# A change to a kernel

A Trainium2 kernel in raw Bass. Each change is traced through the code before it is run; then its result is given, and at the end why.

## The inputs

The reference program's inputs, by name, type and shape:

~~~text
L0_attn_x: float32 [8, 512, 128]
L0_attn_time_decay: float32 [128]
L0_attn_time_first: float32 [128]
L0_attn_W_tm: float32 [128, 384]
L0_attn_g1: float32 [128]
L0_attn_b1: float32 [128]
L0_attn_tmk: float32 [1, 1, 128]
L0_attn_tmv: float32 [1, 1, 128]
L0_attn_tmr: float32 [1, 1, 128]
L0_attn_W_cm: float32 [128, 512]
L0_attn_W_cp: float32 [512, 128]
L0_attn_g2: float32 [128]
L0_attn_b2: float32 [128]
L0_attn_cmk: float32 [1, 1, 128]
L0_attn_cmr: float32 [1, 1, 128]
L0_ffn_Wr: float32 [128, 8]
L0_ffn_br: float32 [8]
L0_ffn_W_up: float32 [4, 128, 341]
L0_ffn_b_up: float32 [4, 341]
L0_ffn_W_down: float32 [8, 341, 128]
L0_ffn_b_down: float32 [8, 128]
~~~

## The kernel

This version passes the check below. Parts that the changes do not touch are left out, as marked.

~~~python
from contextlib import ExitStack
import concourse.bass as bass
from concourse import mybir
ALU = mybir.AluOpType
ACT = mybir.ActivationFunctionType
F32 = mybir.dt.float32
F16 = mybir.dt.float16
BF16 = mybir.dt.bfloat16
I32 = mybir.dt.int32
U32 = mybir.dt.uint32
AX = mybir.AxisListType
PARAMS = ["time_decay", "time_first", "g1", "b1", "tmk", "tmv", "tmr", "g2", "b2", "cmk", "cmr"]
MIXES = ["tmk", "tmv", "tmr", "cmk"]
def rwkv_plus_expert_choice(nc, x, chan_cols, chan_rows, W_tm, W_cm, W_cp, Wr, br, W_up, b_up_t, W_down, b_down, out):
    B, T, C = x.shape
    E = Wr.shape[1]
    NGRP, _, F = W_up.shape
    EG = E // NGRP
    P = 128
    assert C == P and T == 4 * P and E == B and EG == 2
    Q = T // P
    NTOK = B * T
    NF = B * Q
    KTOP = NTOK // E
    NG = KTOP // P
    FJ = [min(P, F - P * j) for j in range((F + P - 1) // P)]
    NJ = W_cm.shape[1] // C
    TP = T + 2
    ROW = C + E
    PAIRS = B // 2
    LN_EPS, WKV_EPS, NEG_INF = 1e-5, 1e-8, -1e38
    LO, HI = 32, KTOP // 32
    TINY, SCALE = 2.0 ** -126, 2.0 ** 100
    EXP_STEPS = (64, 32, 16, 8, 4, 2, 1)
    MAN_BITS = 23
    TURN_STEPS = 7
    assert len(EXP_STEPS) == 7 and 1 + TURN_STEPS * (PAIRS - 1) + 1 == MAN_BITS
    CH = P // E
    W = NTOK // CH
    xn_rows = nc.dram_tensor("xn_rows", [NTOK, ROW], F32, kind="Internal").ap()
    y_base = nc.dram_tensor("y_base", [NTOK, C], F32, kind="Internal").ap()
    x_v = x.rearrange("b (q p) c -> b p q c", q=Q)
    out_v = out.rearrange("b (q p) c -> b p q c", q=Q)
    base_v = y_base.rearrange("(b q p) c -> b p q c", p=P, q=Q)
    rows_v = xn_rows.rearrange("(f p) c -> p f c", p=P)
    ctx = ExitStack()
    with ctx:
        def sb(name, shape, dt=F32):
            return ctx.enter_context(nc.sbuf_tensor(name, shape, dt))
        def pb(name, shape, dt=F32):
            return ctx.enter_context(nc.psum_tensor(name, shape, dt))
        def sem(name):
            return ctx.enter_context(nc.semaphore(name))
        xtok = sb("xtok", [P, B, T])
        htok = sb("htok", [P, B, T])
        xT = sb("xT", [P, B, TP])
        kd = sb("kd", [P, B, T])
        st = sb("st", [P, B, TP])
        vb = sb("vb", [P, B, T])
        rb = sb("rb", [P, B, T])
        ca = sb("ca", [P, B, T])
        cb = sb("cb", [P, B, T])
# ... lines 63 to 65 left out
        negw = sb("negw", [P, 1])
        col = {n: par[:, i:i + 1] for i, n in enumerate(PARAMS)}
# ... lines 68 to 127 left out
        moe = [pb("moe0", [P, T]), pb("moe1", [P, T])]
# ... lines 129 to 164 left out
        r_ready = sem("r_ready")
# ... lines 166 to 168 left out
        relu_ready = sem("relu_ready")
        abexp_ready = sem("abexp_ready")
        s_ready = sem("s_ready")
        lns_ready = sem("lns_ready")
        e_ready = sem("e_ready")
# ... lines 174 to 202 left out
        yo_added = sem("yo_added")
# ... lines 204 to 209 left out
        kk_ready = sem("kk_ready")
        sq_ready = sem("sq_ready")
        dve_sq_ready = sem("dve_sq_ready")
        vv_psum = sem("vv_psum")
        x2_ready = sem("x2_ready")
        x2tok_psum = sem("x2tok_psum")
        base_loaded = [sem("base_loaded0"), sem("base_loaded1")]
        res_ready = sem("res_ready")
        out_stored = sem("out_stored")
        loads = [(par[:, :], chan_cols), (wtm[:, :], W_tm),
                 (mixrow[:, :, :], chan_rows.rearrange("(o n) c -> o n c", o=1).broadcast_to([P, len(MIXES), C])),
                 (wr[:, :], Wr), (brc[:, :], br.rearrange("(e o) -> e o", o=1)),
                 (wcm[:, :], W_cm)]
        late = [(wcp[:, :, :], W_cp.rearrange("(j k) c -> k j c", j=NJ)),
                (wup[:, :, :], W_up.rearrange("g h f -> h g f"))]
        for j, fj in enumerate(FJ):
            late.append((bup[0:fj, :, j], b_up_t[P * j:P * j + fj, :]))
            late.append((wdn[0:fj, :, j, :], W_down[:, P * j:P * j + fj, :].rearrange("e f c -> f e c")))
        late.append((wdn[FJ[-1]:FJ[-1] + 1, :, len(FJ) - 1, :], b_down.rearrange("(o e) c -> o e c", o=1)))
        N_LOADS, N_LATE = 16 * len(loads), 16 * len(late)
        parts = [(0, 1), (2, 3, 4), (5, 6, 7)]
        rs_part = {b: n + 1 for n, mine in enumerate(parts) for b in mine}
        ORDER = [("ln", 0), ("ln", 1), ("ln", 2), ("ln", 3), ("eexp", 0), ("eexp", 1), ("eexp", 2), ("fetch", 0),
                 ("eexp", 3), ("widen", 0), ("fetch", 1), ("gates", 0), ("narrow", 0), ("widen", 1),
                 ("gates", 1), ("fetch", 2), ("narrow", 1), ("gates", 2), ("widen", 2), ("gates", 3),
                 ("fetch", 3), ("narrow", 2), ("x1tok", 0), ("widen", 3), ("fetch", 4), ("narrow", 3),
                 ("x1tok", 1), ("widen", 4), ("xn2T", 0), ("rr", 0), ("fetch", 5), ("narrow", 4), ("up", 0),
                 ("squares", 0), ("x1tok", 2), ("widen", 5), ("xn2T", 1), ("rr", 1), ("fetch", 6), ("narrow", 5),
                 ("up", 1), ("squares", 1), ("x1tok", 3), ("down", 0), ("widen", 6), ("fetch", 7), ("narrow", 6),
                 ("up", 2), ("squares", 2), ("down", 1), ("xn2T", 2), ("rr", 2), ("widen", 7), ("up", 3),
                 ("squares", 3), ("down", 2), ("narrow", 7), ("up", 4), ("squares", 4), ("down", 3), ("xn2T", 3),
                 ("rr", 3), ("up", 5), ("squares", 5), ("down", 4), ("up", 6), ("squares", 6), ("down", 5),
                 ("x2tok", 0), ("x2tok", 1), ("up", 7), ("squares", 7), ("x2tok", 2), ("down", 6), ("x2tok", 3),
                 ("x2tok", 4), ("x2tok", 5), ("down", 7), ("x2tok", 6), ("x2tok", 7)]
        SPLIT_FROM = 5
        tp_turn = {}
        for kind, n in ORDER:
            for b in (2 * n, 2 * n + 1) if kind in ("x1tok", "xn2T") else (n,) if kind == "fetch" else ():
                tp_turn[kind, b] = len(tp_turn)
        act_squares = [(b, j) for b in range(B) for j in range(NJ) if b < SPLIT_FROM or j % 2 == 0]
        dve_squares = [(b, j) for b in range(B) for j in range(NJ) if (b, j) not in act_squares]
        def position(b):
            return (0 if b < 2 else len(EXP_STEPS) + 1 + TURN_STEPS * (b // 2 - 1)) + 3 * (b % 2)
        def rsqrt(engine, link, k, part):
            y, t, u = rs[:, 0:k, part], nt[:, 0:k, part], va[:, 0:k, part]
            link(engine.tensor_scalar(y.bitcast(I32), u.bitcast(I32), -0.5, float(0x5F3759DF), ALU.mult, ALU.add))
            for _ in range(3):
                link(engine.tensor_tensor(t, y, y, ALU.mult))
                link(engine.tensor_tensor(t, t, u, ALU.mult))
                link(engine.tensor_scalar(t, t, -0.5, 1.5, ALU.mult, ALU.add))
                link(engine.tensor_tensor(y, y, t, ALU.mult))
        block = ctx.enter_context(nc.Block())
        @block.sync
        def _(sp):
            def tiles(t, b):
                return t[:, b, :].rearrange("p (q c) -> p q c", q=Q)
            for b in range(B):
                sp.dma_start(tiles(xtok, b), x_v[b, :, :, :]).then_inc(x_loaded[b], 16)
            with nc.allow_non_contiguous_dma(reason="a few hundred bias values"):
                for dst, src in late:
                    sp.dma_start(dst, src).then_inc(late_loaded, 16)
            sp.dma_start(y_base.rearrange("(a n) c -> a (n c)", a=16),
                         x.rearrange("b (h t) c -> (b h) (t c)", h=2)).then_inc(base_copied, 16)
            with sp.Fori(0, PAIRS) as i:
                sp.wait_ge(xn_ready, i * 2 + 2)
                sp.dma_start(rows_v[:, bass.ts(i, 2 * Q), 0:C],
                             htok[:, bass.ts(i, 2), :].rearrange("p b (q c) -> p (b q) c", q=Q)).then_inc(rows_stored, 16)
            sp.wait_ge(prob_ready, 1)
            sp.dma_start(rows_v[:, :, C:ROW], prob[:, :, :]).then_inc(probs_stored, 16)
            sp.wait_ge(yo_added, E)
            for s in range(2):
                sp.dma_start(tiles(xtok, s), base_v[s, :, :, :]).then_inc(base_loaded[s], 16)
            with sp.Fori(1, PAIRS) as i:
                for s in range(2):
                    sp.wait_ge(base_loaded[s], i * 16)
                    sp.dma_start(tiles(xtok, i * 2 + s), base_v[i * 2 + s, :, :, :]).then_inc(base_loaded[s], 16)
            with sp.Fori(0, B) as b:
                sp.wait_ge(res_ready, b + 1)
                sp.dma_start(out_v[b, :, :, :], tiles(xtok, b)).then_inc(out_stored, 16)
            sp.wait_ge(out_stored, 16 * B)
            sp.wait_ge(rows_stored, 16 * PAIRS)
            sp.wait_ge(probs_stored, 16)
        @block.gpsimd
        def _(pool):
            n = [0]
            def link(ins):
                n[0] += 1
                ins.then_inc(pool_step, 1)
                pool.wait_ge(pool_step, n[0])
            g = nc.gpsimd
            g.memset(st[:, :, 0:1], NEG_INF)
# ... lines 301 to 316 left out
            for k, mine in enumerate(parts):
                pool.wait_ge(mv_ready, k + 1)
                part = slice(mine[0] * Q, (mine[-1] + 1) * Q)
                g.tensor_scalar(va[:, 0, part], mv[:, part, 1], 1.0, LN_EPS, ALU.mult, ALU.add)
# ... lines 321 to 323 left out
                g.tensor_scalar(nb[:, part], nb[:, part], -1.0, 0.0, ALU.mult, ALU.add).then_inc(rs_ready, 1)
            pool.wait_ge(w_loaded, N_LOADS)
            g.tensor_scalar(om[:, :], par[:, :], -1.0, 1.0, ALU.mult, ALU.add)
            g.tensor_scalar(negw[:, :], col["time_decay"], -1.0, 0.0, ALU.mult, ALU.add)
            g.tensor_scalar(wrow[:, :], wrow[:, :], col["time_decay"], None, ALU.mult)
# ... lines 329 to 331 left out
            pool.sem_inc(weights_ready, 1)
            pool.wait_ge(xp_ready, 1)
            pool.wait_ge(rows_stored, 16 * PAIRS)
            for b in range(B):
                link(g.tensor_scalar(htok[:, b, :], xT[:, b, 0:T], omc["tmr"], None, ALU.mult))
                pool.wait_ge(r_copied, b + 1)
                g.tensor_tensor(rb[:, b, :], rb[:, b, :], htok[:, b, :], ALU.add).then_inc(r_ready, 1)
            pool.wait_ge(probs_stored, 16)
            pool.wait_ge(base_copied, 16)
            pool.wait_ge(idx_ready, 1)
            def gather(e):
                for k in range(NG):
                    g.indirect_dma_start(out=gath[:, e, k, :], out_offset=None, in_=xn_rows[:, :],
                                         in_offset=bass.IndirectOffsetOnAxis(ap=idx[:, e * NG + k:e * NG + k + 1], axis=0),
                                         ).then_inc(gathered[e], 16)
            def scatter(e):
                s = e % 2
                pool.wait_ge(yo_ready, e + 1)
                for k in range(NG):
                    g.indirect_dma_start(out=y_base[:, :],
                                         out_offset=bass.IndirectOffsetOnAxis(ap=idx[:, e * NG + k:e * NG + k + 1], axis=0),
                                         in_=yo[:, s, k, :], in_offset=None, compute_op=ALU.add).then_inc(scattered[s], 16)
            def landed(e):
                pool.wait_ge(scattered[e % 2], 16 * NG * (e // 2 + 1))
                pool.sem_inc(yo_added, 1)
            ahead = 4
            gather(0)
            gather(1)
            pool.wait_ge(idx_ready, 2)
            link(g.memset(mid[:, :, len(FJ) - 1, :], 1.0))
            pool.sem_inc(mid_ones, 1)
# ... lines 363 to 365 left out
                if e:
                    landed(e - 1)
                scatter(e)
                if e + ahead < E:
                    gather(e + ahead)
            landed(E - 1)
        @block.scalar
        def _(act):
            a = nc.scalar
            for dst, src in loads:
                act.dma_start(dst, src).then_inc(w_loaded, 16)
            a.preload_act_table_set("natural_log_exp_and_others")
            for b in range(B + 1):
                if b < B:
                    act.wait_ge(xT_psum, b + 1)
                    a.copy(xT[:, b, 1:T + 1], tp[b % 2][:, :]).then_inc(xT_ready, 1)
                if b == 0:
                    act.wait_ge(w_loaded, N_LOADS)
                else:
                    act.wait_ge(lgT_psum, b)
                    a.activation(rb[0:E, b - 1, :], mm[(b - 1) % 2][0:E, :], ACT.Identity, bias=brc[:, 0:1]).then_inc(lgT_ready, 1)
            def h_token_major(b):
                act.wait_ge(rs_ready, rs_part[b])
                act.wait_ge(x_loaded[b], 16)
                for q in range(Q):
                    f = b * Q + q
                    last = a.activation(vb[:, b, P * q:P * q + P], xtok[:, b, P * q:P * q + P], ACT.Identity,
                                        bias=nb[:, f:f + 1], scale=rs[:, 1, f:f + 1])
                last.then_inc(h_ready, 1)
            h_token_major(0)
            act.wait_ge(lmax_ready, 1)
            a.activation(prob[:, :, :], prob[:, :, :], ACT.Exp).then_inc(lexp_ready, 1)
            def h_channel_major(b):
                act.wait_ge(hT_psum, b + 1)
                a.activation(ca[:, b, :], tp[b == 1][:, :], ACT.Identity, bias=col["b1"], scale=col["g1"]).then_inc(hT_ready, 1)
            def copy_r(b):
                act.wait_ge(r_psum, b + 1)
                a.copy(rb[:, b, :], kvr_ps[b % 2][2][:, :]).then_inc(r_copied, 1)
            def abexp(i):
                act.wait_ge(ab_ready, i + 1)
                act.wait_ge(r_psum, 2 * i + 2)
                a.activation(ca[:, 2 * i:2 * i + 2, :], kd[:, 2 * i:2 * i + 2, :], ACT.Relu, bias=negw[:, 0:1])
                a.activation(cb[:, 2 * i:2 * i + 2, :], kd[:, 2 * i:2 * i + 2, :], ACT.Relu, bias=col["time_decay"],
                             scale=-1.0).then_inc(relu_ready, 1)
                act.wait_ge(relu_ready, i + 1)
                a.activation(ca[:, 2 * i:2 * i + 2, :], ca[:, 2 * i:2 * i + 2, :], ACT.Exp, scale=-1.0)
                a.activation(cb[:, 2 * i:2 * i + 2, :], cb[:, 2 * i:2 * i + 2, :], ACT.Exp, scale=-1.0).then_inc(abexp_ready, 1)
            h_channel_major(0)
            h_token_major(1)
            h_channel_major(1)
            for i in range(PAIRS):
# ... lines 417 to 421 left out
                abexp(i)
            def ln(i):
                act.wait_ge(s_ready, 2 * i + 2)
                a.activation(st[:, 2 * i:2 * i + 2, 0:T], st[:, 2 * i:2 * i + 2, 0:T], ACT.Ln,
                             bias=weps[:, 0:1]).then_inc(lns_ready, 1)
            def eexp(i):
                act.wait_ge(e_ready, i + 1)
                a.activation(ca[:, 2 * i:2 * i + 2, :], ca[:, 2 * i:2 * i + 2, :], ACT.Exp, scale=-1.0)
                a.activation(cb[:, 2 * i:2 * i + 2, :], cb[:, 2 * i:2 * i + 2, :], ACT.Exp).then_inc(eexp_ready, 1)
            def gates(i):
                act.wait_ge(e_ready, i + 1)
                if i == 0:
                    act.wait_ge(r_ready, B)
                a.activation(kd[:, 2 * i:2 * i + 2, :], kd[:, 2 * i:2 * i + 2, :], ACT.Sigmoid, bias=col["time_first"])
                a.activation(rb[:, 2 * i:2 * i + 2, :], rb[:, 2 * i:2 * i + 2, :], ACT.Sigmoid).then_inc(gates_ready, 1)
            def fetch(e):
                n = tp_turn["fetch", e]
                act.wait_ge(tp_filled, n + 1)
                if e == 0:
                    act.wait_ge(idx_psum, 2)
                a.copy(xg[:, e % 2, :], tp[n % 2][:, :]).then_inc(tp_copied, 1)
            def widen(e):
                if e == 0:
                    act.wait_ge(mid_ones, 1)
                    act.wait_ge(late_loaded, N_LATE)
                for j, fj in enumerate(FJ):
                    act.wait_ge(up_psum, e * len(FJ) + (j + 1))
                    a.activation(mid[0:fj, e % 2, j, :], moe[j % 2][0:fj, :], ACT.Silu,
                                 bias=bup[0:fj, e // EG, j:j + 1]).then_inc(mid_ready, 1)
            def narrow(e):
                act.wait_ge(down_psum, e + 1)
                if e >= 2:
                    act.wait_ge(yo_added, e - 1)
                for k in range(NG):
                    last = a.activation(yo[:, e % 2, k, :], moe[1][:, C * k:C * k + C], ACT.Copy,
                                        scale=gath[:, e, k, C + e:C + e + 1])
                last.then_inc(yo_ready, 1)
            def x1tok(i):
                for b in (2 * i, 2 * i + 1):
                    n = tp_turn["x1tok", b]
                    act.wait_ge(tp_filled, n + 1)
                    a.copy(ca[:, b, :], tp[n % 2][:, :]).then_inc(tp_copied, 1)
            def xn2T(i):
                for b in (2 * i, 2 * i + 1):
                    n = tp_turn["xn2T", b]
                    act.wait_ge(tp_filled, n + 1)
                    a.activation(rb[:, b, :], tp[n % 2][:, :], ACT.Identity, bias=col["b2"], scale=col["g2"])\
                        .then_inc(tp_copied, 1)
            def rr(i):
                act.wait_ge(z_ready, i + 1)
                a.activation(cb[:, 2 * i:2 * i + 2, :], cb[:, 2 * i:2 * i + 2, :], ACT.Sigmoid).then_inc(rr_ready, 1)
            def squares(b):
                for j in range(NJ):
                    if (b, j) not in act_squares:
                        continue
                    n, z = act_squares.index((b, j)), rel[:, b % 2, j, :]
                    act.wait_ge(kk_ready, b * NJ + (j + 1))
                    a.activation(z, z, ACT.Relu).then_inc(act_step, 1)
                    act.wait_ge(act_step, n + 1)
                    a.activation(z, z, ACT.Square).then_inc(sq_ready, 1)
            for kind, n in ORDER:
                {"ln": ln, "eexp": eexp, "gates": gates, "fetch": fetch, "widen": widen, "narrow": narrow, "x1tok": x1tok, "xn2T": xn2T, "rr": rr,
                 "squares": squares}.get(kind, lambda n: None)(n)
        @block.vector
        def _(dve):
            v = nc.vector
            steps = [0]
            per = [0, 0]
            def link(ins):
                per[0] += 1
                ins.then_inc(dve_step, 1)
                dve.wait_ge(dve_step, per[1] + (steps[0] + per[0]))
            def turn(i, size):
                steps[0] += per[0] if not isinstance(per[1], int) or per[1] == 0 else 0
                per[0], per[1] = 0, i * size
            def turned(size, turns):
                assert per[0] == size, (per[0], size)
                steps[0] += size * turns
                per[0], per[1] = 0, 0
            def statistics(t, b):
                for q in range(Q):
                    last = v.bn_stats(stats[:, b * Q + q, :], t[:, b, P * q:P * q + P])
                return last
            def aggregate(b):
                for q in range(Q):
                    last = v.bn_aggr(mv[:, b * Q + q, :], stats[:, b * Q + q, :])
                return last
            def normalise(dst, src, b, k):
                for q in range(Q):
                    f = b * Q + q
                    last = v.tensor_scalar(dst[:, b, P * q:P * q + P], src[:, b, P * q:P * q + P], mv[:, f, 0:1],
                                           rs[:, k, f:f + 1], ALU.subtract, ALU.mult)
                return last
            for n in range(len(parts) + 1):
# ... lines 516 to 523 left out
                if n >= 1:
                    dve.wait_ge(rs_ready, n)
                    for b in parts[n - 1]:
                        normalise(htok, xtok, b, 0).then_inc(xn_ready, 1)
            def mix(dst, b, name, psum, psum_sem, ready, first=0):
                dve.wait_ge(psum_sem, b + (1 + first))
                v.scalar_tensor_tensor(dst[:, b, :], xT[:, b, 0:T], omc[name], psum[:, :],
                                       ALU.mult, ALU.add).then_inc(ready, 1)
            def coefficients(i):
                d = kd[:, bass.ts(i, 2), :]
                v.tensor_scalar(ca[:, bass.ts(i, 2), :], d, col["time_decay"], 0.0, ALU.subtract, ALU.max)
                v.tensor_scalar(cb[:, bass.ts(i, 2), :], d, col["time_decay"], 0.0, ALU.subtract, ALU.min)\
                    .then_inc(e_ready, 1)
            dve.wait_ge(logits_psum, B)
            link(v.tensor_reduce(rmax[:, :], lg, AX.X, ALU.max))
            v.tensor_tensor(prob[:, :, :], lg, rmax[:, :].unsqueeze(2).broadcast_to([P, NF, E]), ALU.subtract)\
                .then_inc(lmax_ready, 1)
            dve.wait_ge(xT_ready, B)
            v.tensor_copy(xT[:, :, 0:1], xT[:, :, 1:2]).then_inc(xp_ready, 1)
# ... lines 543 to 551 left out
            def reach():
                with nc.allow_low_precision(reason="counts up to 256 are exact in bfloat16"):
                    v.tensor_scalar(hit[:, :], pE[:, :], cand[:, 0:1], 0.0, ALU.is_ge, ALU.add, accum_out=cnt[:, 0:1])\
                        .then_inc(cnt_ready, 1)
            def exponent_step(n):
                dve.wait_ge(count_psum, n + 1)
                h = EXP_STEPS[n] / 2
                if h >= 1:
                    link(v.tensor_scalar(ok[:, :], cps, KTOP - 0.5, 2.0 ** h - 2.0 ** -h, ALU.is_ge, ALU.mult))
                    link(v.scalar_tensor_tensor(cand[:, :], ok[:, :], 2.0 ** -h, cand[:, :], ALU.add, ALU.mult))
                    reach()
            def mantissa_step(n):
                dve.wait_ge(count_psum, n + len(EXP_STEPS) + 1)
                link(v.tensor_scalar(ok[:, :], cps, KTOP - 0.5, 0.5, ALU.is_ge, ALU.subtract))
                link(v.scalar_tensor_tensor(cand[:, :], ok[:, :], delta[:, 0:1], cand[:, :], ALU.mult, ALU.add))
                reach()
                v.tensor_scalar(delta[:, :], delta[:, :], 0.5, None, ALU.mult)
            def running_max(b):
                dve.wait_ge(k_ready, b + 1)
                v.tensor_tensor_scan(st[:, b, 1:T + 1], wrow[:, :], kd[:, b, :], NEG_INF,
                                     ALU.add, ALU.max).then_inc(m_ready, 1)
            def below_max(i):
                dve.wait_ge(m_ready, i * 2 + 2)
                v.tensor_tensor(kd[:, bass.ts(i, 2), :], kd[:, bass.ts(i, 2), :], st[:, bass.ts(i, 2), 0:T], ALU.subtract)\
                    .then_inc(ab_ready, 1)
            def mix_k(b, s):
                mix(kd, b, "tmk", kvr_ps[s][0], k_psum, k_ready)
            def mix_v(b, s):
                mix(vb, b, "tmv", kvr_ps[s][1], v_psum, v_ready)
# ... lines 581 to 618 left out
            def exp_sum(b):
                dve.wait_ge(abexp_ready, b // 2 + 1)
                v.tensor_tensor_scan(st[:, b, 1:T + 1], ca[:, b, :], cb[:, b, :], 1.0, ALU.mult, ALU.add)\
                    .then_inc(s_ready, 1)
# ... lines 623 to 646 left out
            link(v.tensor_copy(lo16[:, :], slot_lo[:, :]))
            dve.wait_ge(rows_stored, 16 * PAIRS)
            dve.wait_ge(h_ready, B)
            dve.wait_ge(r_ready, B)
            def experts_half(t, g):
                return t.rearrange("p (l n) -> p l n", l=2)[:, :, P // 2 * g:P // 2 * (g + 1)]
            def one_hot_hi(g):
                for h in range(HI):
                    last = v.tensor_scalar(experts_half(oh_hi[:, h, :], g), experts_half(hi16[:, :], g), float(h), None,
                                           ALU.is_equal)
                link(last)
                oh = oh_hi.rearrange("p h (l n) -> p h l n", l=2)
                for l in range(2):
                    half = slice(P // 2 * g, P // 2 * (g + 1))
                    v.tensor_tensor(oh[:, :, l, half], oh[:, :, l, half],
                                    centred[:, P * l:P * l + P][:, half].unsqueeze(1).broadcast_to([P, HI, P // 2]), ALU.mult)
            def one_hot_lo(g):
                for l in range(LO):
                    last = v.tensor_scalar(experts_half(oh_lo[:, l, :], g), experts_half(lo16[:, :], g), float(l), None,
                                           ALU.is_equal)
                last.then_inc(onehot_ready, 1)
            def indices(g):
                dve.wait_ge(idx_psum, g + 1)
                f_v = idxf[:, :].rearrange("l (e h) -> l e h", e=E)[:, E // 2 * g:E // 2 * (g + 1), :]
                link(v.tensor_scalar(f_v, idx_ps[:, E // 2 * g:E // 2 * (g + 1), :], float(NTOK // 2), None, ALU.add))
                f_g = idxf[:, :].rearrange("l (n j) -> l n j", j=P // LO)
                half = slice(E * NG // 2 * g, E * NG // 2 * (g + 1))
                for j in range(P // LO):
                    last = v.tensor_copy(idx[LO * j:LO * j + LO, half], f_g[:, half, j])
                last.then_inc(idx_ready, 1)
            one_hot_hi(0)
            one_hot_lo(0)
            one_hot_hi(1)
            exp_sum(2)
            indices(0)
            one_hot_lo(1)
            for b in range(3, B):
                exp_sum(b)
            def above_state(i):
                dve.wait_ge(lns_ready, i + 1)
                link(v.tensor_tensor(kd[:, bass.ts(i, 2), :], kd[:, bass.ts(i, 2), :], st[:, bass.ts(i, 2), 0:T], ALU.subtract))
                coefficients(i)
            above_state(0)
            indices(1)
            with dve.Fori(1, PAIRS) as i:
                turn(i - 1, 1)
                above_state(i)
            turned(1, PAIRS - 1)
            dve.wait_ge(lns_ready, PAIRS)
            link(v.memset(st[:, :, 0:1], 0.0))
            with dve.Fori(0, PAIRS) as i:
                turn(i, 1)
                dve.wait_ge(eexp_ready, i + 1)
                link(v.tensor_tensor(cb[:, bass.ts(i, 2), :], cb[:, bass.ts(i, 2), :], vb[:, bass.ts(i, 2), :], ALU.mult))
                for s in range(2):
                    b = i * 2 + s
                    v.tensor_tensor_scan(st[:, b, 1:T + 1], ca[:, b, :], cb[:, b, :], 0.0, ALU.mult, ALU.add)\
                        .then_inc(aa_ready, 1)
            turned(1, PAIRS)
            def attended(i):
                pr = slice(2 * i, 2 * i + 2)
                dve.wait_ge(gates_ready, i + 1)
                dve.wait_ge(aa_ready, i * 2 + 2)
                y, aa, x1 = ca[:, pr, :], st[:, pr, 0:T], xT[:, pr, 1:T + 1]
                link(v.tensor_tensor(y, vb[:, pr, :], aa, ALU.subtract))
                link(v.tensor_tensor(y, y, kd[:, pr, :], ALU.mult))
                link(v.tensor_tensor(y, y, aa, ALU.add))
                link(v.tensor_tensor(y, y, rb[:, pr, :], ALU.mult))
                link(v.tensor_tensor(x1, y, x1, ALU.add))
                v.tensor_copy(xT[:, pr, 0:1], xT[:, pr, T:T + 1]).then_inc(x1_ready, 1)
            def normalise_x1(i):
                mine = (2 * i, 2 * i + 1)
                for b in mine:
                    dve.wait_ge(tp_copied, tp_turn["x1tok", b] + 1)
                    last = statistics(ca, b)
                link(last)
# ... lines 723 to 728 left out
                for b in mine:
                    normalise(ca, ca, b, 0).then_inc(xn2_ready, 1)
            def mix_terms(i):
                pr = slice(2 * i, 2 * i + 2)
                xp = xT[:, pr, 0:T]
                v.tensor_scalar(kd[:, pr, :], xp, omc["cmk"], None, ALU.mult)
                link(v.tensor_scalar(cb[:, pr, :], xp, omc["cmr"], None, ALU.mult))
            def receptance(i):
                pr = slice(2 * i, 2 * i + 2)
                dve.wait_ge(tp_copied, tp_turn["xn2T", 2 * i + 1] + 1)
                v.scalar_tensor_tensor(cb[:, pr, :], rb[:, pr, :], col["cmr"], cb[:, pr, :], ALU.mult, ALU.add)\
                    .then_inc(z_ready, 1)
            def square(b, j):
                z = rel[:, b % 2, j, :]
                dve.wait_ge(kk_ready, NJ * b + j + 1)
                v.scalar_tensor_tensor(z, z, 0.0, z, ALU.max, ALU.mult).then_inc(dve_sq_ready, 1)
            def hidden(b):
                if b >= 2:
                    dve.wait_ge(vv_psum, b - 1)
                for j in range(NJ):
                    n = NJ * b + j
                    dve.wait_ge(kk_psum, n + 1)
                    v.tensor_tensor(rel[:, b % 2, j, :], kk_ps[n % 3][:, :], kd[:, b, :], ALU.add).then_inc(kk_ready, 1)
                    if (b, j - 1) in dve_squares:
                        square(b, j - 1)
                if (b, NJ - 1) in dve_squares:
                    square(b, NJ - 1)
            def x2(b):
                dve.wait_ge(vv_psum, b + 1)
                dve.wait_ge(rr_ready, b // 2 + 1)
                link(v.tensor_tensor(st[:, b, 0:T], mv_ps[:, :], cb[:, b, :], ALU.mult))
                v.tensor_tensor(st[:, b, 0:T], st[:, b, 0:T], xT[:, b, 1:T + 1], ALU.add).then_inc(x2_ready, 1)
            def result(b):
                dve.wait_ge(x2tok_psum, b + 1)
                dve.wait_ge(base_loaded[b % 2], 16 * (b // 2 + 1))
                v.tensor_tensor(xtok[:, b, :], xtok[:, b, :], moe[b % 2][:, :], ALU.add).then_inc(res_ready, 1)
            for stage, n in [(attended, 0), (attended, 1), (mix_terms, 0), (normalise_x1, 0), (attended, 2),
                             (receptance, 0), (mix_terms, 1), (normalise_x1, 1), (hidden, 0), (attended, 3),
                             (receptance, 1), (hidden, 1), (mix_terms, 2), (normalise_x1, 2), (x2, 0), (hidden, 2),
                             (receptance, 2), (x2, 1), (hidden, 3), (mix_terms, 3), (normalise_x1, 3), (x2, 2),
                             (hidden, 4), (receptance, 3), (x2, 3), (hidden, 5), (x2, 4), (hidden, 6), (x2, 5),
                             (result, 0), (hidden, 7), (result, 1), (result, 2), (x2, 6), (result, 3), (result, 4),
                             (result, 5), (x2, 7), (result, 6), (result, 7)]:
                stage(n)
        @block.tensor
        def _(pe):
            t = nc.tensor
            def wait(s, value):
                if value > 0:
                    pe.wait_ge(s, value)
            pe.wait_ge(consts_ready, 1)
            def logits(b):
                if b == 0:
                    pe.wait_ge(w_loaded, N_LOADS)
                wait(xT_ready, b + 1)
                wait(lgT_ready, b - 1)
                t.matmul(mm[b % 2][0:E, :], wr[:, :], xT[:, b, 1:T + 1], start=True, stop=True).then_inc(lgT_psum, 1)
            def logits_token_major(b):
                wait(lgT_ready, b + 1)
                for q in range(Q):
                    last = t.transpose(lg[:, Q * b + q, :], rb[0:E, b, P * q:P * q + P], ident[0:E, 0:E])
                last.then_inc(logits_psum, 1)
            for b in range(B + 2):
                if b < B:
                    wait(xn_ready, b + 1)
                    wait(xT_ready, b - 1)
                    for q in range(Q):
                        last = t.transpose(tp[b % 2][:, P * q:P * q + P], htok[:, b, P * q:P * q + P], ident[:, :])
# ... lines 797 to 801 left out
            def h_transposed(b):
                wait(h_ready, b + 1)
                wait(hT_ready, 1 if b == 2 else b if b > 2 else 0)
                for q in range(Q):
                    last = t.transpose(tp[b == 1][:, P * q:P * q + P], vb[:, b, P * q:P * q + P], ident[:, :])
                last.then_inc(hT_psum, 1)
            def kvr(b, n):
                ready, done = ((k_ready, k_psum), (v_ready, v_psum), (r_copied, r_psum))[n]
                wait(hT_ready, b + 1)
                wait(ready, b - 1)
                t.matmul(kvr_ps[b % 2][n][:, :], wtm[:, C * n:C * n + C], ca[:, b, :], start=True, stop=True).then_inc(done, 1)
# ... lines 813 to 848 left out
            def transposed(kind, b, src):
                n = tp_turn[kind, b]
                wait(tp_copied, n - 1)
                for q in range(Q):
                    last = t.transpose(tp[n % 2][:, P * q:P * q + P], src[:, P * q:P * q + P], ident[:, :])
                last.then_inc(tp_filled, 1)
            def fetch(e):
                pe.wait_ge(gathered[e], 16 * NG)
                n = tp_turn["fetch", e]
                wait(tp_copied, n - 1)
                for k in range(NG):
                    last = t.transpose(tp[n % 2][:, P * k:P * k + P], gath[:, e, k, 0:C], ident[:, :])
                last.then_inc(tp_filled, 1)
            def widen(e):
# ... lines 863 to 865 left out
                for j, fj in enumerate(FJ):
# ... lines 867 to 870 left out
                    if j == 2:
                        wait(mid_ready, len(FJ) * e + 1)
                    t.matmul(moe[j % 2][0:fj, :], wup[:, e // EG, P * j:P * j + fj], xg[:, e % 2, :],
                             start=True, stop=True).then_inc(up_psum, 1)
            def narrow(e):
                wait(mid_ready, len(FJ) * (e + 1))
                for k in range(NG):
                    for j, fj in enumerate(FJ):
                        rows = fj + (j == len(FJ) - 1)
                        last = t.matmul(moe[1][:, C * k:C * k + C], mid[0:rows, e % 2, j, P * k:P * k + P],
                                        wdn[0:rows, e, j, :], start=(j == 0), stop=(j == len(FJ) - 1))
                last.then_inc(down_psum, 1)
            def x1tok(i):
                pe.wait_ge(x1_ready, i + 1)
                for b in (2 * i, 2 * i + 1):
                    transposed("x1tok", b, xT[:, b, 1:T + 1])
            def xn2T(i):
                for b in (2 * i, 2 * i + 1):
                    pe.wait_ge(xn2_ready, b + 1)
                    transposed("xn2T", b, ca[:, b, :])
            def up(b):
                wait(tp_copied, tp_turn["xn2T", b] + 1)
                for j in range(NJ):
                    n = NJ * b + j
                    wait(kk_ready, n - 2)
                    t.matmul(kk_ps[n % 3][:, :], wcm[:, C * j:C * j + C], rb[:, b, :], start=True, stop=True).then_inc(kk_psum, 1)
            def down(b):
                wait(x2_ready, b)
                for j in range(NJ):
                    if (b, j) in act_squares:
                        wait(sq_ready, act_squares.index((b, j)) + 1)
                    else:
                        wait(dve_sq_ready, dve_squares.index((b, j)) + 1)
                    last = t.matmul(mv_ps[:, :], wcp[:, j, :], rel[:, b % 2, j, :], start=(j == 0), stop=(j == NJ - 1))
                last.then_inc(vv_psum, 1)
            def x2tok(b):
                pe.wait_ge(x2_ready, b + 1)
                wait(yo_ready, E)
                wait(res_ready, b - 1)
                for q in range(Q):
                    last = t.transpose(moe[b % 2][:, P * q:P * q + P], st[:, b, P * q:P * q + P], ident[:, :])
                last.then_inc(x2tok_psum, 1)
            for kind, n in ORDER:
                {"fetch": fetch, "widen": widen, "narrow": narrow, "x1tok": x1tok, "xn2T": xn2T, "up": up, "down": down, "x2tok": x2tok}\
                    .get(kind, lambda n: None)(n)
def kernel(**inputs):
# ... lines 917 to 932 left out
    for name, a in laid_out.items():
        a = _np.ascontiguousarray(a)
        arrays[f"in_{name}"] = a
        args.append(nc.dram_tensor(f"in_{name}", a.shape, _mybir.dt.from_np(a.dtype), kind="ExternalInput").ap())
    shape = laid_out["x"].shape
    args.append(nc.dram_tensor("out_0", shape, _mybir.dt.float32, kind="ExternalOutput").ap())
# ... lines 939 to 942 left out
~~~

## The check

Each version is built for the chip and then run in the instruction-level simulator with its race detector on. The run must end, and the outputs must be finite and agree with the reference within bounds. A version can fail by a data race, a semaphore race, a deadlock, NaN or inf, wrong values, a read of memory that it has not written, or a refusal by the build. The simulator fills memory that was never written with NaN and refuses most reads of bytes that still belong to an earlier tile.

## Change 1, to the kernel above

~~~diff
--- before.py
+++ after.py
@@ -38,10 +38,9 @@
     CH = P // E
     W = NTOK // CH
     xn_rows = nc.dram_tensor("xn_rows", [NTOK, ROW], F32, kind="Internal").ap()
-    y_base = nc.dram_tensor("y_base", [NTOK, C], F32, kind="Internal").ap()
     x_v = x.rearrange("b (q p) c -> b p q c", q=Q)
     out_v = out.rearrange("b (q p) c -> b p q c", q=Q)
-    base_v = y_base.rearrange("(b q p) c -> b p q c", p=P, q=Q)
+    out_rows = out.rearrange("b t c -> (b t) c")
     rows_v = xn_rows.rearrange("(f p) c -> p f c", p=P)
     ctx = ExitStack()
     with ctx:
@@ -213,9 +212,8 @@
         vv_psum = sem("vv_psum")
         x2_ready = sem("x2_ready")
         x2tok_psum = sem("x2tok_psum")
-        base_loaded = [sem("base_loaded0"), sem("base_loaded1")]
-        res_ready = sem("res_ready")
-        out_stored = sem("out_stored")
+        x2tok_ready = sem("x2tok_ready")
+        out_added = sem("out_added")
         loads = [(par[:, :], chan_cols), (wtm[:, :], W_tm),
                  (mixrow[:, :, :], chan_rows.rearrange("(o n) c -> o n c", o=1).broadcast_to([P, len(MIXES), C])),
                  (wr[:, :], Wr), (brc[:, :], br.rearrange("(e o) -> e o", o=1)),
@@ -229,19 +227,20 @@
         N_LOADS, N_LATE = 16 * len(loads), 16 * len(late)
         parts = [(0, 1), (2, 3, 4), (5, 6, 7)]
         rs_part = {b: n + 1 for n, mine in enumerate(parts) for b in mine}
-        ORDER = [("ln", 0), ("ln", 1), ("ln", 2), ("ln", 3), ("eexp", 0), ("eexp", 1), ("eexp", 2), ("fetch", 0),
-                 ("eexp", 3), ("widen", 0), ("fetch", 1), ("gates", 0), ("narrow", 0), ("widen", 1),
-                 ("gates", 1), ("fetch", 2), ("narrow", 1), ("gates", 2), ("widen", 2), ("gates", 3),
-                 ("fetch", 3), ("narrow", 2), ("x1tok", 0), ("widen", 3), ("fetch", 4), ("narrow", 3),
-                 ("x1tok", 1), ("widen", 4), ("xn2T", 0), ("rr", 0), ("fetch", 5), ("narrow", 4), ("up", 0),
-                 ("squares", 0), ("x1tok", 2), ("widen", 5), ("xn2T", 1), ("rr", 1), ("fetch", 6), ("narrow", 5),
-                 ("up", 1), ("squares", 1), ("x1tok", 3), ("down", 0), ("widen", 6), ("fetch", 7), ("narrow", 6),
-                 ("up", 2), ("squares", 2), ("down", 1), ("xn2T", 2), ("rr", 2), ("widen", 7), ("up", 3),
-                 ("squares", 3), ("down", 2), ("narrow", 7), ("up", 4), ("squares", 4), ("down", 3), ("xn2T", 3),
-                 ("rr", 3), ("up", 5), ("squares", 5), ("down", 4), ("up", 6), ("squares", 6), ("down", 5),
-                 ("x2tok", 0), ("x2tok", 1), ("up", 7), ("squares", 7), ("x2tok", 2), ("down", 6), ("x2tok", 3),
-                 ("x2tok", 4), ("x2tok", 5), ("down", 7), ("x2tok", 6), ("x2tok", 7)]
-        SPLIT_FROM = 5
+        ORDER = [("ln", 0), ("ln", 1), ("ln", 2), ("ln", 3), ("gates", 0), ("eexp", 0), ("eexp", 1),
+                 ("gates", 1), ("fetch", 0), ("eexp", 2), ("widen", 0), ("eexp", 3), ("gates", 2), ("narrow", 0),
+                 ("fetch", 1), ("fetch", 2), ("widen", 1), ("narrow", 1), ("fetch", 3), ("widen", 2),
+                 ("x1tok", 0), ("narrow", 2), ("widen", 3), ("narrow", 3), ("fetch", 4), ("x1tok", 1),
+                 ("x1tok", 2), ("fetch", 5), ("xn2T", 0), ("widen", 4), ("fetch", 6), ("gates", 3),
+                 ("narrow", 4), ("up", 0), ("widen", 5), ("xn2T", 1), ("squares", 0), ("narrow", 5),
+                 ("fetch", 7), ("up", 1), ("widen", 6), ("down", 0), ("rr", 0), ("squares", 1), ("x1tok", 3),
+                 ("narrow", 6), ("up", 2), ("widen", 7), ("down", 1), ("squares", 2), ("narrow", 7), ("xn2T", 2),
+                 ("rr", 1), ("up", 3), ("squares", 3), ("squares", 4), ("down", 2), ("x2tok", 0), ("xn2T", 3),
+                 ("x2tok", 1), ("rr", 2), ("up", 4), ("x2tok", 2), ("down", 3), ("up", 5), ("down", 4),
+                 ("rr", 3), ("x2tok", 3), ("up", 6), ("down", 5), ("squares", 5), ("squares", 6), ("up", 7),
+                 ("down", 6), ("x2tok", 4), ("x2tok", 5), ("down", 7), ("x2tok", 6), ("squares", 7),
+                 ("x2tok", 7)]
+        SPLIT_FROM = 6
         tp_turn = {}
         for kind, n in ORDER:
             for b in (2 * n, 2 * n + 1) if kind in ("x1tok", "xn2T") else (n,) if kind == "fetch" else ():
@@ -255,6 +254,10 @@
             link(engine.tensor_scalar(y.bitcast(I32), u.bitcast(I32), -0.5, float(0x5F3759DF), ALU.mult, ALU.add))
             for _ in range(3):
                 link(engine.tensor_tensor(t, y, y, ALU.mult))
+                if engine is nc.vector:
+                    link(engine.scalar_tensor_tensor(t, t, -0.5, u, ALU.mult, ALU.mult))
+                    link(engine.scalar_tensor_tensor(y, t, 1.5, y, ALU.add, ALU.mult))
+                    continue
                 link(engine.tensor_tensor(t, t, u, ALU.mult))
                 link(engine.tensor_scalar(t, t, -0.5, 1.5, ALU.mult, ALU.add))
                 link(engine.tensor_tensor(y, y, t, ALU.mult))
@@ -268,7 +271,7 @@
             with nc.allow_non_contiguous_dma(reason="a few hundred bias values"):
                 for dst, src in late:
                     sp.dma_start(dst, src).then_inc(late_loaded, 16)
-            sp.dma_start(y_base.rearrange("(a n) c -> a (n c)", a=16),
+            sp.dma_start(out.rearrange("b (h t) c -> (b h) (t c)", h=2),
                          x.rearrange("b (h t) c -> (b h) (t c)", h=2)).then_inc(base_copied, 16)
             with sp.Fori(0, PAIRS) as i:
                 sp.wait_ge(xn_ready, i * 2 + 2)
@@ -276,17 +279,6 @@
                              htok[:, bass.ts(i, 2), :].rearrange("p b (q c) -> p (b q) c", q=Q)).then_inc(rows_stored, 16)
             sp.wait_ge(prob_ready, 1)
             sp.dma_start(rows_v[:, :, C:ROW], prob[:, :, :]).then_inc(probs_stored, 16)
-            sp.wait_ge(yo_added, E)
-            for s in range(2):
-                sp.dma_start(tiles(xtok, s), base_v[s, :, :, :]).then_inc(base_loaded[s], 16)
-            with sp.Fori(1, PAIRS) as i:
-                for s in range(2):
-                    sp.wait_ge(base_loaded[s], i * 16)
-                    sp.dma_start(tiles(xtok, i * 2 + s), base_v[i * 2 + s, :, :, :]).then_inc(base_loaded[s], 16)
-            with sp.Fori(0, B) as b:
-                sp.wait_ge(res_ready, b + 1)
-                sp.dma_start(out_v[b, :, :, :], tiles(xtok, b)).then_inc(out_stored, 16)
-            sp.wait_ge(out_stored, 16 * B)
             sp.wait_ge(rows_stored, 16 * PAIRS)
             sp.wait_ge(probs_stored, 16)
         @block.gpsimd
@@ -348,7 +340,7 @@
                 s = e % 2
                 pool.wait_ge(yo_ready, e + 1)
                 for k in range(NG):
-                    g.indirect_dma_start(out=y_base[:, :],
+                    g.indirect_dma_start(out=out_rows,
                                          out_offset=bass.IndirectOffsetOnAxis(ap=idx[:, e * NG + k:e * NG + k + 1], axis=0),
                                          in_=yo[:, s, k, :], in_offset=None, compute_op=ALU.add).then_inc(scattered[s], 16)
             def landed(e):
@@ -369,6 +361,11 @@
                 if e + ahead < E:
                     gather(e + ahead)
             landed(E - 1)
+            for b in range(B):
+                pool.wait_ge(x2tok_ready, b + 1)
+                g.dma_start(out_v[b, :, :, :], ca[:, b, :].rearrange("p (q c) -> p q c", q=Q),
+                            accum_op=ALU.add).then_inc(out_added, 16)
+            pool.wait_ge(out_added, 16 * B)
         @block.scalar
         def _(act):
             a = nc.scalar
@@ -426,6 +423,9 @@
                              bias=weps[:, 0:1]).then_inc(lns_ready, 1)
             def eexp(i):
                 act.wait_ge(e_ready, i + 1)
+                a.activation(ca[:, 2 * i:2 * i + 2, :], kd[:, 2 * i:2 * i + 2, :], ACT.Relu, bias=negw[:, 0:1])\
+                    .then_inc(relu_ready, 1)
+                act.wait_ge(relu_ready, PAIRS + i + 1)
                 a.activation(ca[:, 2 * i:2 * i + 2, :], ca[:, 2 * i:2 * i + 2, :], ACT.Exp, scale=-1.0)
                 a.activation(cb[:, 2 * i:2 * i + 2, :], cb[:, 2 * i:2 * i + 2, :], ACT.Exp).then_inc(eexp_ready, 1)
             def gates(i):
@@ -479,9 +479,17 @@
                     a.activation(z, z, ACT.Relu).then_inc(act_step, 1)
                     act.wait_ge(act_step, n + 1)
                     a.activation(z, z, ACT.Square).then_inc(sq_ready, 1)
+            def x2tok(b):
+                act.wait_ge(x2tok_psum, b + 1)
+                a.copy(ca[:, b, :], moe[b % 2][:, :]).then_inc(x2tok_ready, 1)
+            table = "ln and exp"
             for kind, n in ORDER:
+                if kind in ("ln", "eexp") and table != "ln and exp":
+                    a.preload_act_table_set("natural_log_exp_and_others")
+                table = {"ln": "ln and exp", "eexp": "ln and exp", "widen": "silu", "gates": "sigmoid",
+                         "rr": "sigmoid"}.get(kind, table)
                 {"ln": ln, "eexp": eexp, "gates": gates, "fetch": fetch, "widen": widen, "narrow": narrow, "x1tok": x1tok, "xn2T": xn2T, "rr": rr,
-                 "squares": squares}.get(kind, lambda n: None)(n)
+                 "squares": squares, "x2tok": x2tok}.get(kind, lambda n: None)(n)
         @block.vector
         def _(dve):
             v = nc.vector
@@ -529,11 +537,6 @@
                 dve.wait_ge(psum_sem, b + (1 + first))
                 v.scalar_tensor_tensor(dst[:, b, :], xT[:, b, 0:T], omc[name], psum[:, :],
                                        ALU.mult, ALU.add).then_inc(ready, 1)
-            def coefficients(i):
-                d = kd[:, bass.ts(i, 2), :]
-                v.tensor_scalar(ca[:, bass.ts(i, 2), :], d, col["time_decay"], 0.0, ALU.subtract, ALU.max)
-                v.tensor_scalar(cb[:, bass.ts(i, 2), :], d, col["time_decay"], 0.0, ALU.subtract, ALU.min)\
-                    .then_inc(e_ready, 1)
             dve.wait_ge(logits_psum, B)
             link(v.tensor_reduce(rmax[:, :], lg, AX.X, ALU.max))
             v.tensor_tensor(prob[:, :, :], lg, rmax[:, :].unsqueeze(2).broadcast_to([P, NF, E]), ALU.subtract)\
@@ -680,29 +683,20 @@
             exp_sum(2)
             indices(0)
             one_hot_lo(1)
-            for b in range(3, B):
-                exp_sum(b)
             def above_state(i):
+                pr = slice(2 * i, 2 * i + 2)
                 dve.wait_ge(lns_ready, i + 1)
-                link(v.tensor_tensor(kd[:, bass.ts(i, 2), :], kd[:, bass.ts(i, 2), :], st[:, bass.ts(i, 2), 0:T], ALU.subtract))
-                coefficients(i)
-            above_state(0)
-            indices(1)
-            with dve.Fori(1, PAIRS) as i:
-                turn(i - 1, 1)
-                above_state(i)
-            turned(1, PAIRS - 1)
-            dve.wait_ge(lns_ready, PAIRS)
-            link(v.memset(st[:, :, 0:1], 0.0))
-            with dve.Fori(0, PAIRS) as i:
-                turn(i, 1)
+                link(v.tensor_tensor(kd[:, pr, :], kd[:, pr, :], st[:, pr, 0:T], ALU.subtract))
+                v.tensor_scalar(cb[:, pr, :], kd[:, pr, :], col["time_decay"], 0.0, ALU.subtract, ALU.min)\
+                    .then_inc(e_ready, 1)
+            def recurrence(i):
+                pr = slice(2 * i, 2 * i + 2)
+                v.memset(st[:, pr, 0:1], 0.0)
                 dve.wait_ge(eexp_ready, i + 1)
-                link(v.tensor_tensor(cb[:, bass.ts(i, 2), :], cb[:, bass.ts(i, 2), :], vb[:, bass.ts(i, 2), :], ALU.mult))
-                for s in range(2):
-                    b = i * 2 + s
+                link(v.tensor_tensor(cb[:, pr, :], cb[:, pr, :], vb[:, pr, :], ALU.mult))
+                for b in (2 * i, 2 * i + 1):
                     v.tensor_tensor_scan(st[:, b, 1:T + 1], ca[:, b, :], cb[:, b, :], 0.0, ALU.mult, ALU.add)\
                         .then_inc(aa_ready, 1)
-            turned(1, PAIRS)
             def attended(i):
                 pr = slice(2 * i, 2 * i + 2)
                 dve.wait_ge(gates_ready, i + 1)
@@ -758,17 +752,14 @@
                 dve.wait_ge(rr_ready, b // 2 + 1)
                 link(v.tensor_tensor(st[:, b, 0:T], mv_ps[:, :], cb[:, b, :], ALU.mult))
                 v.tensor_tensor(st[:, b, 0:T], st[:, b, 0:T], xT[:, b, 1:T + 1], ALU.add).then_inc(x2_ready, 1)
-            def result(b):
-                dve.wait_ge(x2tok_psum, b + 1)
-                dve.wait_ge(base_loaded[b % 2], 16 * (b // 2 + 1))
-                v.tensor_tensor(xtok[:, b, :], xtok[:, b, :], moe[b % 2][:, :], ALU.add).then_inc(res_ready, 1)
-            for stage, n in [(attended, 0), (attended, 1), (mix_terms, 0), (normalise_x1, 0), (attended, 2),
-                             (receptance, 0), (mix_terms, 1), (normalise_x1, 1), (hidden, 0), (attended, 3),
-                             (receptance, 1), (hidden, 1), (mix_terms, 2), (normalise_x1, 2), (x2, 0), (hidden, 2),
-                             (receptance, 2), (x2, 1), (hidden, 3), (mix_terms, 3), (normalise_x1, 3), (x2, 2),
-                             (hidden, 4), (receptance, 3), (x2, 3), (hidden, 5), (x2, 4), (hidden, 6), (x2, 5),
-                             (result, 0), (hidden, 7), (result, 1), (result, 2), (x2, 6), (result, 3), (result, 4),
-                             (result, 5), (x2, 7), (result, 6), (result, 7)]:
+            for stage, n in [(exp_sum, 3), (exp_sum, 4), (exp_sum, 5), (exp_sum, 6), (exp_sum, 7), (above_state, 0),
+                             (indices, 1), (above_state, 1), (above_state, 2), (above_state, 3), (recurrence, 0),
+                             (recurrence, 1), (recurrence, 2), (recurrence, 3), (attended, 0), (attended, 1),
+                             (attended, 2), (normalise_x1, 0), (mix_terms, 0), (normalise_x1, 1), (hidden, 0),
+                             (attended, 3), (receptance, 0), (hidden, 1), (normalise_x1, 2), (mix_terms, 1), (x2, 0),
+                             (hidden, 2), (normalise_x1, 3), (x2, 1), (mix_terms, 2), (hidden, 3), (receptance, 1),
+                             (x2, 2), (hidden, 4), (receptance, 2), (x2, 3), (hidden, 5), (mix_terms, 3),
+                             (receptance, 3), (x2, 4), (hidden, 6), (x2, 5), (hidden, 7), (x2, 6), (x2, 7)]:
                 stage(n)
         @block.tensor
         def _(pe):
@@ -906,7 +897,7 @@
             def x2tok(b):
                 pe.wait_ge(x2_ready, b + 1)
                 wait(yo_ready, E)
-                wait(res_ready, b - 1)
+                wait(x2tok_ready, b - 1)
                 for q in range(Q):
                     last = t.transpose(moe[b % 2][:, P * q:P * q + P], st[:, b, P * q:P * q + P], ident[:, :])
                 last.then_inc(x2tok_psum, 1)
~~~

### Trace

1. The hunks in order.
 - `y_base` and `base_v` go; `out_rows` views `out` as token rows.
 - `base_loaded`, `res_ready` and `out_stored` go; `x2tok_ready` and `out_added` come.
 - `ORDER` is rewritten for ScalarE and TensorE; `SPLIT_FROM` goes from 5 to 6.
 - `rsqrt` gets a fused form on VectorE.
 - sync copies x into `out` and loses the tail loads and stores.
 - gpsimd scatters into `out_rows`, then adds `ca[:, b, :]` to `out` by accumulating DMA.
 - ScalarE `eexp` computes `ca` from `kd` by Relu, using `relu_ready`.
 - ScalarE gets `x2tok`, PSUM `moe` to `ca`, and table preloads.
 - VectorE loses `coefficients` and `result`; `above_state` and the stage list are rewritten, and `recurrence` is new.
 - TensorE `x2tok` waits on `x2tok_ready`.

2. `out` as accumulator. Is the base copy complete before the scatters? gpsimd still has `pool.wait_ge(base_copied, 16)` ahead of the gathers. The final adds follow `landed(E - 1)`. Each `landed(e)` waits 16*NG*(e//2+1) on its slot: `landed(6)` takes slot 0 to 64*NG and `landed(7)` takes slot 1 there. All scatters have therefore landed, as the Trainium skill's DMA page demands for an accumulate next to another access of the same bytes. The eight adds touch disjoint batches. They are issued from gpsimd, where accumulation is legal, and `out_added` is awaited at 16*B. This closes.

3. `rsqrt` fused. Old: t = y*y, t*u, -0.5t+1.5, y*t. New: (t*-0.5)*u, then (t+1.5)*y. The algebra is the same and every step is linked.

4. `ca` at the tail. Can `x2tok(b)` on ScalarE overwrite `ca` while it is still read? Its last earlier reader is the TensorE transpose in `xn2T`. ScalarE `xn2T(0)` has waited `tp_filled` for b=0 and 1 long before `x2tok(0)`. For b=6, ScalarE `xn2T(3)` also precedes `x2tok(6)`. The DMA reads after `x2tok_ready >= b+1`. This closes.

5. `moe` banks. TensorE `x2tok(0)` waits `yo_ready >= 8`, so every expert read of `moe` has ended. `x2tok(2)` waits `x2tok_ready >= 1`, the copy of bank 0. This closes.

6. `exp_sum` against `eexp`. The new Relu overwrites `ca`, which `exp_sum` reads. The stage list puts `exp_sum` 3 to 7 before `above_state(0)`, and `eexp(0)` waits `e_ready >= 1`, raised by a later VectorE instruction on a FIFO queue. The Relu wait counts are `PAIRS + i + 1` = 5, 6, 7, 8 after four increments in `abexp`. This closes.

7. `kd` in `eexp`. The new line reads it: `a.activation(ca[...], kd[...], ACT.Relu, bias=negw[:, 0:1])`. Who last wrote `kd` for pair 0? `above_state(0)` writes d = kd - st. But `gates` also writes it in place: `a.activation(kd[...], kd[...], ACT.Sigmoid, bias=col["time_first"])`. In the new `ORDER`, `("gates", 0)` stands directly before `("eexp", 0)`. The ScalarE stream for pair 0 is:
 - wait `e_ready >= 1`, wait `r_ready >= 8`
 - Sigmoid kd to kd
 - Sigmoid rb to rb, increments `gates_ready`
 - table preload
 - wait `e_ready >= 1`
 - Relu reads kd.

8. Is the Sigmoid's write ordered with the Relu's read? `gates_ready` is waited on only by VectorE `attended`. The second `e_ready >= 1` was already met before the Sigmoid, so it orders nothing. The Relu's own `relu_ready` wait comes after it. The VectorE page of the Trainium skill measures a stale same-engine read after write when no semaphore stands between; it names a ScalarE accumulator case too. The kernel guards such pairs itself: `act.wait_ge(relu_ready, i + 1)` in `abexp` and `act.wait_ge(act_step, n + 1)` in `squares`. Here no wait stands between write and read of `kd[:, 0:2, :]`. That is an unordered read after write.

9. Values if the order did hold: ca would be exp(-relu(sigmoid(d + time_first) - w)) in place of exp(-relu(d - w)), while `cb` was formed from the true d by VectorE. Pair 0 would be wrong in either case. The other pairs: `eexp(1)` precedes `gates(1)`, `eexp(2)` and `eexp(3)` precede `gates(2)` and `gates(3)`. Only pair 0 is hit.

10. `recurrence`. `v.memset(st[:, pr, 0:1], 0.0)` follows all `above_state` reads of `st`, each of which is linked, and `lns_ready` was awaited for each pair, so `ln` has finished writing there. The linked multiply follows the memset and covers it before `attended` reads. This closes.

11. VectorE stages. `mix_terms(1)` precedes `hidden(2)`, `mix_terms(2)` precedes `hidden(4)`, `mix_terms(3)` precedes `hidden(6)`. Each `receptance(i)` follows `mix_terms(i)` and precedes `x2(2i)`. `normalise_x1` is partly left out; its printed lines keep their waits.

12. `ORDER` across ScalarE and TensorE, middle. ScalarE has `squares(4)` before `x2tok(0)`, and TensorE has `up(4)` after `x2tok(1)`. Does it lock? TensorE `x2tok(0)` and `x2tok(1)` need no `x2tok_ready`. `xn2T(3)` has turns 22 and 23 and needs `tp_copied >= 22`, which ScalarE reached after `xn2T(2)`. `up(4)` is therefore reached. `down(5)` before `squares(5)`: ScalarE reaches `squares(5)` after `x2tok(3)`, which TensorE issues before `down(5)`. No cycle there.

13. The end of `ORDER`: `("down", 7), ("x2tok", 6), ("squares", 7), ("x2tok", 7)`. TensorE `down(7)` waits `sq_ready` for (7, 0), since with `SPLIT_FROM = 6` even j belongs to ScalarE. ScalarE reaches `squares(7)` only past `x2tok(6)`, which waits `x2tok_psum >= 7`. That increment is in TensorE `x2tok(6)`, behind `down(7)`. Each waits on the other: a certain hang, but at the tail.

14. Ranking. Two faults are present on every schedule. The unordered `kd` access between `gates(0)` and `eexp(0)` runs before any expert is widened; the hang of `down(7)` against `squares(7)` comes at the last batch. The race detector should meet the first during the run, before the engines stall. A hang reported instead remains possible if the cycle is found before the run or races are gathered only at its end. Wrong values cannot be reached, as the outputs never complete. The forecast is a data race on `kd` for pair 0.

Verdict before the run: it fails with a data race (chance of passing: 2 in 100).

### Result

The version failed with a data race.

~~~text
RaceCondition: Single-core race (core 0)
READ(kd) without proper synchronization with prior op WRITE(kd) which is Activation instruction #92, but this READ is only synchronized with Activation instructions through #88.
Prior Instruction I-660 : ACT Activation wait:S[r_ready]>=8 out=[dt.float32@kd_set:[[4096, 128], [1, 1024]]] in=[dt.float32@kd_set:[[4096, 128], [1, 1024]], dt.float32@par_set+1:[[11, 128], [1, 1]], 1, 0] func=ActivationFunctionType.Sigmoid 
Current Instruction I-664 : ACT Activation wait:S[e_ready]>=1 out=[dt.float32@ca_set:[[4096, 128], [1, 1024]]] in=[dt.float32@kd_set:[[4096, 128], [1, 1024]], dt.float32@negw_set:[[1, 128], [1, 1]], 1, 0] func=ActivationFunctionType.Relu  update:S[relu_ready]++1
~~~

## Trying a fix

Steps 7 and 8 found this: Activation's I-660 is the Sigmoid write of `kd` in `gates(0)`, #92; I-664 is the Relu read in `eexp(0)`, ordered only through #88. `eexp(0)` must precede `gates(0)`; step 13's tail hang needs `squares(7)` before `x2tok(6)`.

~~~diff
--- before.py
+++ after.py
@@ -228,5 +228,5 @@
         parts = [(0, 1), (2, 3, 4), (5, 6, 7)]
         rs_part = {b: n + 1 for n, mine in enumerate(parts) for b in mine}
-        ORDER = [("ln", 0), ("ln", 1), ("ln", 2), ("ln", 3), ("gates", 0), ("eexp", 0), ("eexp", 1),
+        ORDER = [("ln", 0), ("ln", 1), ("ln", 2), ("ln", 3), ("eexp", 0), ("gates", 0), ("eexp", 1),
                  ("gates", 1), ("fetch", 0), ("eexp", 2), ("widen", 0), ("eexp", 3), ("gates", 2), ("narrow", 0),
                  ("fetch", 1), ("fetch", 2), ("widen", 1), ("narrow", 1), ("fetch", 3), ("widen", 2),
@@ -239,5 +239,5 @@
                  ("x2tok", 1), ("rr", 2), ("up", 4), ("x2tok", 2), ("down", 3), ("up", 5), ("down", 4),
                  ("rr", 3), ("x2tok", 3), ("up", 6), ("down", 5), ("squares", 5), ("squares", 6), ("up", 7),
-                 ("down", 6), ("x2tok", 4), ("x2tok", 5), ("down", 7), ("x2tok", 6), ("squares", 7),
+                 ("down", 6), ("x2tok", 4), ("x2tok", 5), ("down", 7), ("squares", 7), ("x2tok", 6),
                  ("x2tok", 7)]
         SPLIT_FROM = 6
~~~

The `relu_ready` wait at 5 now completes the Relu's read of the true `kd` before the Sigmoid overwrites it, which cures order and values together. At the tail `squares(7)` needs only `hidden(7)`, which `up(7)` feeds, so `down(7)` can finish before `x2tok(6)`. Semaphore totals and `tp_turn` stay the same. A fault in the left-out waits or the accumulating stores could still show; a pass is likely. Chance of passing: 87 in 100.

The patched version passed the check.

The pass confirms that the race on `kd` is gone and the run ends with right values; it was not run on a chip. The patch cures the fault: `eexp(0)` reads d before `gates(0)` overwrites it. It gives up only the early place of `gates(0)`. The swap of `squares(7)` breaks a cycle that the code shows; no run tested it alone.

## Why change 1 failed

The deciding rule is that a read after a write on one engine needs a wait or an explicit drain that covers the write. The message applies it here, and the VectorE page of the Trainium skill measures it for related cases. Before the change `eexp(0)` came first, and `ca` came from VectorE in `coefficients`, so `eexp` did not read `kd` at all.

A wait between the Sigmoid and the Relu would only have silenced the detector, because the Relu would then read gate values. On a chip, once the Sigmoid's write has landed, `ca` for pair 0 is computed from the gate instead of d; only a fully stale read would give the right number.

The trace in hindsight. Steps 7 and 8 decided it. Step 9 is false in "Pair 0 would be wrong in either case": without order, a fully stale read of `kd` would return the original d and the right `ca`; with order the value is wrong. The result settles the doubt in step 14 over race or hang: the race is reported first. The hang in step 13 follows from the code, but no run showed it, since the first run reported only the race and the patched version had both swaps. Step 11 left `normalise_x1` open on omitted lines; it does not bear on the race.

To carry over. When a change reorders stages on one engine or gives a stage a new read, list the writers of the buffer among the stages now ahead of the read. Then check both that a wait or an explicit drain covers the last write and that the value it leaves is the one wanted.
